# A change to a kernel

A Trainium2 kernel in Tile for eight cores. Each change is traced through the code before it is run; then its result is given, and at the end why.

## The inputs

From the reference program:

~~~python
kernel_name = 'mk_adj_preln_d1_adj_r2_568cc6'
_drawn_inputs = setup_float32
def setup_float32(seed: int=0):
    np.random.seed(seed)
    _w = jnp.asarray
    def _rec_inputs():
        import jax
        import jax.numpy as jnp
        _gk = jax.random.key(0)
        x = 7.22e-05 + 1 * jax.random.normal(jax.random.fold_in(_gk, 1), (4096, 256), jnp.float32)
        _a = jax.random.bernoulli(jax.random.fold_in(_gk, 2), 0.000488281, (4096, 4096))
        _a = jnp.logical_or(_a, jnp.eye(4096, dtype=bool))
        _af = _a.astype(jnp.float32)
        _af = _af * jax.random.uniform(jax.random.fold_in(_gk, 3), (4096, 4096), jnp.float32, 0.05, 1)
        adj = _af
        return (x, adj)
    x, adj = _rec_inputs()
    def _L0_gnn_setup():
        import jax, jax.numpy as jnp
        import numpy as np
        N = 8192
        F_IN = 256
        F_OUT = 256
        key = jax.random.key(0)
        k = jax.random.split(key, 6)
        h = jax.random.normal(k[0], (N, F_IN), dtype=jnp.float32)
        adj = jax.random.uniform(k[1], (N, N), dtype=jnp.float32)
        W_neigh = jax.random.normal(k[2], (F_OUT, F_IN), dtype=jnp.float32) * (1.0 / np.sqrt(F_IN))
        b_neigh = jax.random.normal(k[3], (F_OUT,), dtype=jnp.float32) * 0.01
        W_self = jax.random.normal(k[4], (F_OUT, F_IN), dtype=jnp.float32) * (1.0 / np.sqrt(F_IN))
        b_self = jax.random.normal(k[5], (F_OUT,), dtype=jnp.float32) * 0.01
        return {'h': h, 'adj': adj, 'W_neigh': W_neigh, 'b_neigh': b_neigh, 'W_self': W_self, 'b_self': b_self}
    _L0_gnn_all = _L0_gnn_setup()
    _L0_gnn_in = {k: v for k, v in _L0_gnn_all.items() if k in ('W_neigh', 'b_neigh', 'W_self', 'b_self')}
    del _L0_gnn_all
    return {'x': x, 'adj': adj, 'L0_gnn_W_neigh': _L0_gnn_in['W_neigh'], 'L0_gnn_b_neigh': _L0_gnn_in['b_neigh'], 'L0_gnn_W_self': _L0_gnn_in['W_self'], 'L0_gnn_b_self': _L0_gnn_in['b_self']}
def setup_float32(seed=0):
    import zlib
    import numpy as np
    out = dict(_drawn_inputs(seed))
    spreads = {}
    factors = {'L0_gnn_b_neigh': 8.0, 'L0_gnn_b_self': 8.0}
    for name, (base, spread) in spreads.items():
        noise = np.random.default_rng([zlib.crc32(name.encode()), seed]).standard_normal(out[name].shape)
        drawn = base * np.exp(spread * noise) if base else spread * noise
        out[name] = jnp.asarray(drawn.astype(out[name].dtype))
    for name, factor in factors.items():
        out[name] = (out[name] * factor).astype(out[name].dtype)
    return out
def setup_inputs():
    return {k: jnp.asarray(v).astype(jnp.bfloat16) for k, v in setup_float32(0).items()}
~~~

## The kernel

This version passes the check below.

~~~python
import concourse.bass as bass
import concourse.tile as tile
from concourse import mybir
from concourse.libnrt import PhysicalAddress, get_dma_mask_from_physical, logical_to_physical_core_id
from concourse.masks import make_identity
BF = mybir.dt.bfloat16
F32 = mybir.dt.float32
I32 = mybir.dt.int32
ALU = mybir.AluOpType
ACTF = mybir.ActivationFunctionType
ENG = mybir.EngineType
NR = 8
ND = 4
F = 256
RPC = 512
NB = RPC // 128
GW = 258
PW = 258
SYNC = mybir.DependencyInfo(mybir.DependencyClass.Sync, mybir.DependencyReason.DATA)
def input_shard_spec():
    return {"x": (("core_a", "core_b", "hbm"), None), "adj": (None, "core_a")}
def phys_of(arm, rank):
    base = arm.logical - arm.logical % NR
    return logical_to_physical_core_id(base + rank, arm.node_id_4 & 1, trn_type="TRN2")
def kernel(tc, ins, outs):
    nc = tc.nc
    x, adj = ins["x"], ins["adj"]
    wn, bn = ins["L0_gnn_W_neigh"], ins["L0_gnn_b_neigh"]
    ws, bs = ins["L0_gnn_W_self"], ins["L0_gnn_b_self"]
    out = outs[0]
    with (
        tc.sbuf_pool(name="const", bufs=1) as cp,
        tc.sbuf_pool(name="work", bufs=2) as wp,
        tc.psum_pool(name="pacc", bufs=4) as pacc,
        tc.psum_pool(name="pt", bufs=2) as ptp,
        tc.psum_pool(name="pm", bufs=2) as pmp,
        tc.manual_schedule(engines={ENG.PE, ENG.Activation, ENG.DVE, ENG.Pool, ENG.SP}),
    ):
        xk = cp.tile([128, NB, F], BF, name="xk")
        xv = x.rearrange("(I m e) f -> I m (e f)", I=2, e=2)
        wnat = [cp.tile([128, 2, F], BF, name=f"wnat{w}") for w in range(2)]
        nc.sync.dma_start(out=xk[:, 0], in_=xv[0, :, 0:F])
        nc.scalar.dma_start(out=wnat[0][:, 0], in_=wn[0:128])
        nc.sync.dma_start(out=wnat[0][:, 1], in_=wn[128:256])
        A = [[[cp.tile([128, 8, cols], BF, name=f"A{h}{I}{c}") for c in range(RPC // cols)] for I in range(2)]
             for h, cols in enumerate((RPC // 2, RPC))]
        for arm in tc.SwitchCoreId([ENG.SP]):
            rank = arm.logical % NR
            for h in range(2):
                for I in range(2):
                    row = (rank if h else (rank + ND) % NR) * RPC + 256 * I
                    for c, a in enumerate(A[h][I]):
                        cols = a.shape[2]
                        for p in range(ND):
                            col = p * RPC + c * cols
                            nc.sync.dma_start(out=a[32 * p:32 * p + 32], in_=adj[row:row + 256, col:col + cols].rearrange("(r g) k -> r g k", g=8))
        warm = cp.tile([128, 512], BF, name="warm")
        nc.vector.memset(warm[:], 0.0)
        idb = cp.tile([128, 128], BF, name="idb")
        make_identity(nc, idb[:])
        nc.gpsimd.dma_start(out=xk[:, 1], in_=xv[0, :, F:2 * F])
        nc.gpsimd.dma_start(out=xk[:, 2:4].rearrange("p e f -> p (e f)"), in_=xv[1])
        b2 = cp.tile([2, F], BF, name="b2")
        ones = cp.tile([2, 128], BF, name="ones")
        nc.vector.memset(ones[:], 1.0)
        GO = cp.tile([128, NB, GW], BF, name="GO")
        nc.gpsimd.memset(GO[:, :, F:GW], 1.0)
        nc.gpsimd.dma_start(out=wnat[1][:], in_=ws.rearrange("(b p) f -> p b f", p=128))
        for b, bias in enumerate((bn, bs)):
            nc.gpsimd.dma_start(out=b2[b:b + 1, :], in_=bias.rearrange("(o f) -> o f", o=1))
        PS = [cp.tile([128, PW], BF, name=f"PS{j}") for j in range(NB)]
        deg = cp.tile([128, NB], F32, name="deg")
        epst = cp.tile([128, 1], F32, name="epst")
        tiny = cp.tile([128, 1], F32, name="tiny")
        nc.vector.memset(epst[:], 1e-5)
        nc.scalar.activation(tiny[:], epst[:], ACTF.Sqrt)
        pwarm = pacc.tile([128, 512], F32, name="pwarm", tag="acc")
        def keep_warm(n, cols=512):
            for _ in range(n):
                nc.tensor.matmul(pwarm[:, 0:cols], lhsT=warm[:, 0:128], rhs=warm[:, 0:cols], start=True, stop=True)
        keep_warm(5)
        stats = cp.tile([128, NB, 6], F32, name="stats")
        mv = cp.tile([128, NB, 2], F32, name="mv")
        rstd = cp.tile([128, NB], F32, name="rstd")
        h = cp.tile([128, NB, F], BF, name="h")
        def stat(i):
            nc.vector.bn_stats(out=stats[:, i], in_=xk[:, i])
        def aggregate(i):
            nc.vector.bn_aggr(out=mv[:, i], in_=stats[:, i])
        def center(i, mean=None):
            mean = mv[:, i, 0:1] if mean is None else mean
            nc.vector.tensor_scalar(out=h[:, i], in0=xk[:, i], scalar1=mean, scalar2=0.0, op0=ALU.subtract, op1=ALU.max)
        def deviation(b, e=None):
            e = b + 1 if e is None else e
            nc.scalar.activation(rstd[:, b:e], mv[:, b:e, 1], ACTF.Sqrt, bias=epst[:], scale=1.0)
        def reciprocal_std(b, e=None):
            e = b + 1 if e is None else e
            nc.vector.reciprocal(rstd[:, b:e], rstd[:, b:e])
        wT = [cp.tile([128, 2, F], BF, name=f"wT{w}") for w in range(2)]
        def w_transpose(w, ob, evac=nc.scalar.copy):
            pw = pacc.tile([128, 2, 128], BF, name="pw", tag="acc")
            for fh in range(2):
                nc.tensor.transpose(pw[:, fh], wnat[w][:, ob, fh * 128:(fh + 1) * 128], idb[:])
            evac(wT[w][:, :, ob * 128:(ob + 1) * 128], pw[:])
        hT = cp.tile([128, 2, NB, 128], BF, name="hT")
        def h_transpose(i, evac=nc.scalar.copy):
            ph = ptp.tile([128, 2, 128], BF, name="ph", tag="t")
            for fh in range(2):
                nc.tensor.transpose(ph[:, fh], h[:, i, fh * 128:(fh + 1) * 128], idb[:])
            evac(hT[:, :, i], ph[:])
        def project(i, w, dst, pool=pmp, tag="m", parts=1):
            pg = pool.tile([128, F], F32, name="pg", tag=tag)
            for c in range(parts):
                cs = slice(c * F // parts, (c + 1) * F // parts)
                for fh in range(2):
                    nc.tensor.matmul(pg[:, cs], lhsT=hT[:, fh, i], rhs=wT[w][:, fh, cs], start=(fh == 0), stop=(fh == 1))
            nc.scalar.activation(dst, pg[:], ACTF.Copy, scale=rstd[:, i:i + 1])
        GM = [cp.tile([128, 4, GW], BF, name=f"GM{i}") for i in range(NB)]
        PT = [cp.tile([128, PW], BF, name=f"PT{j}") for j in range(NB)]
        OB = [[cp.tile([128, NR // n, F], BF, name=f"OB{j}{D}") for D in range(n)] for j, n in enumerate((1, 1, 1, 2))]
        with tc.collective(replica_groups=[list(range(NR))], shared_outs=[o[:] for o in GM + PT + sum(OB, [])], sems=NB + 2 + NB + 1 + 1) as cc:
            arrived_g, arrived_pt = cc.sems[0:NB], cc.sems[NB:NB + 2]
            arrived_ob = [cc.sems[6:7], cc.sems[7:8], cc.sems[8:9], cc.sems[9:11]]
            sent = cc.sems[11]
            def send_g(i):
                for arm in tc.SwitchCoreId([ENG.Pool]):
                    rank = arm.logical % NR
                    P = rank % ND
                    there = [PhysicalAddress.from_phys(phys_of(arm, rank - P + q)) for q in range(ND)]
                    def piece(u):
                        return ([GO[32 * u:32 * u + 32, i]],
                                [bass.Dst(GM[i][32 * P:32 * P + 32, u], rid=pa.rid, pnc=pa.pnc, write_sem=arrived_g[i].sem) for pa in there])
                    cc.remote_dma_fused([bass.RemoteDMATransfer(dma_engine_mask=0xFFFF, pieces=[piece(u) for u in range(4)])], local_sem=sent)
            AT = [[cp.tile([128, 8, 128], I32, name=f"AT{h}{i}") for i in range(NB)] for h in range(2)]
            def transpose_adj(h, i, I):
                parts = A[h][i // 2]
                src = parts[I if len(parts) == 2 else 0][:].bitcast(I32).rearrange("p (g e) (w c) -> p e w g c", e=2, c=32)[:, i % 2]
                if len(parts) == 1:
                    src = src[:, 4 * I:4 * I + 4]
                nc.vector.transpose(AT[h][i][:, 4 * I:4 * I + 4].rearrange("p w (r g) -> p w g r", g=4), src)
            selft = cp.tile([128, NB, F], F32, name="selft")
            def project_self(i):
                project(i, 1, selft[:, i], *((pmp, "m") if i >= 2 else (pacc, "acc")))
            mean0 = cp.tile([128, 1], F32, name="mean0")
            scaled = cp.tile([128, F], BF, name="scaled")
            nc.vector.tensor_scalar(out=scaled[:], in0=xk[:, 0], scalar1=1.0 / F, scalar2=0.0, op0=ALU.mult, op1=ALU.add, accum_out=mean0[:])
            center(0, mean0[:])
            w_transpose(0, 0)
            stat(0)
            aggregate(0)
            stat(1)
            h_transpose(0)
            w_transpose(0, 1, nc.vector.tensor_copy)
            keep_warm(2, 128)
            aggregate(1)
            deviation(0, 2)
            center(1)
            reciprocal_std(0, 2)
            project(0, 0, GO[:, 0, 0:F], parts=2)
            send_g(0)
            keep_warm(1, 128)
            stat(2)
            aggregate(2)
            h_transpose(1, nc.vector.tensor_copy)
            deviation(2)
            project(1, 0, GO[:, 1, 0:F])
            send_g(1)
            center(2)
            h_transpose(2)
            stat(3)
            reciprocal_std(2)
            aggregate(3)
            center(3)
            h_transpose(3)
            deviation(3)
            transpose_adj(0, 0, 0)
            project(2, 0, GO[:, 2, 0:F])
            send_g(2)
            for ob in range(2):
                w_transpose(1, ob)
            reciprocal_std(3)
            transpose_adj(0, 1, 0)
            for j, I in ((0, 1), (1, 1), (2, 0), (3, 0), (2, 1), (3, 1)):
                transpose_adj(0, j, I)
            for i in range(NB):
                cc.wait_inc(arrived_g[i], 64, acquire=[GM[i][:]])
            def mm(acc, h, j, i, first, last, cols=(0, GW - 1)):
                for u in range(4):
                    lw = AT[h][j][:, 4 * (i // 2) + u].bitcast(BF).rearrange("p (r e) -> p r e", e=2)[:, :, i % 2]
                    nc.tensor.matmul(acc[:], lhsT=lw, rhs=GM[i][:, u, cols[0]:cols[1]], start=(first and u == 0), stop=(last and u == 3))
            def send_partial(j):
                for arm in tc.SwitchCoreId([ENG.Pool]):
                    rank = arm.logical % NR
                    p1 = phys_of(arm, rank ^ ND)
                    pa = PhysicalAddress.from_phys(p1)
                    cc.remote_dma(PT[j][:], PS[j][:], remote_sem=arrived_pt[j // 2], pid=pa.pnc, routing_id=pa.rid, dma_engine_mask=get_dma_mask_from_physical(arm.pa.phys, p1), local_sem=sent)
            def partial(j, acc):
                nc.scalar.copy(PS[j][:, 0:F], acc[:, 0:F])
                d, hi, lo = deg[:, j:j + 1], PS[j][:, F:F + 1], PS[j][:, F + 1:F + 2]
                nc.scalar.activation(d, acc[:, F:F + 1], ACTF.Identity, bias=epst[:], scale=1.0)
                nc.scalar.copy(hi, d)
                nc.scalar.activation(lo, hi, ACTF.Identity, bias=d, scale=-1.0)
                send_partial(j)
            acc = [pacc.tile([128, GW - 1], F32, name="acc", tag="acc") for _ in range(2)]
            for i in range(NB):
                for j in range(2):
                    mm(acc[j], 0, j, i, i == 0, i == NB - 1)
                    if i == 0 and j == 0:
                        project(3, 0, GO[:, 3, 0:F])
                        send_g(3)
                    elif 2 * i + j <= NB:
                        project_self(2 * i + j - 1)
                    if i == 1 and j == 0:
                        pb = ptp.tile([128, F], F32, name="pb", tag="t")
                        nc.tensor.matmul(pb[:], lhsT=ones[:], rhs=b2[:], start=True, stop=True)
                        bsum = cp.tile([128, F], F32, name="bsum")
                        xb = cp.tile([128, NB, F], F32, name="xb")
                        nc.scalar.copy(bsum[:], pb[:])
                        for b in range(NB):
                            nc.gpsimd.tensor_tensor(out=xb[:, b], in0=xk[:, b], in1=bsum[:], op=ALU.add)
            partial(0, acc[0])
            partial(1, acc[1])
            acc = [pacc.tile([128, GW - 1], F32, name="acc", tag="acc") for _ in range(2)]
            for I in range(2):
                for j in range(2):
                    for i in (2 * I, 2 * I + 1):
                        mm(acc[j], 0, j + 2, i, i == 0, i == NB - 1)
                    if I == 1:
                        partial(j + 2, acc[j])
            for i in range(NB):
                nc.vector.tensor_tensor(out=selft[:, i], in0=selft[:, i], in1=xb[:, i], op=ALU.add)
            outv = out.rearrange("(r I m e) f -> I e m r f", r=NR, I=2, e=2)
            def divide(j, sums, recip, cols):
                t = wp.tile([128, F], BF, name="t")
                n = cols[1] - cols[0]
                c = slice(*cols)
                nc.vector.scalar_tensor_tensor(out=t[:, 0:n], in0=sums, scalar=recip, in1=selft[:, j, c], op0=ALU.mult, op1=ALU.add)
                nc.vector.tensor_tensor(out=OB[j][0][:, 0, c], in0=t[:, 0:n], in1=xk[:, j, c], op=ALU.max)
            def gather_sums(j, a):
                rd = wp.tile([128, 1], F32, name="rd")
                num = wp.tile([128, F], F32, name="num")
                nc.vector.tensor_tensor(out=rd[:], in0=a[:, F:F + 1], in1=pdeg[:, j:j + 1], op=ALU.add)
                nc.vector.tensor_tensor(out=num[:], in0=a[:, 0:F], in1=PT[j][:, 0:F], op=ALU.add)
                nc.vector.reciprocal(rd[:], rd[:])
                return num, rd
            def finish(j, a):
                if j < 2:
                    num, rd = gather_sums(j, a)
                else:
                    num, rd = a, wp.tile([128, 1], F32, name="rd")
                    nc.vector.reciprocal(rd[:], a[:, F:F + 1])
                divide(j, num[:, 0:F], rd[:], (0, F))
                deliver(j)
            def finish_aside(j, a):
                num, rd = gather_sums(j, a)
                nc.scalar.activation(num[:], num[:], ACTF.Copy, scale=rd[:])
                t = wp.tile([128, F], BF, name="t")
                nc.gpsimd.tensor_tensor(out=t[:], in0=num[:], in1=selft[:, j], op=ALU.add)
                for b, I in ((2, 0), (2, 1)):
                    transpose_adj(1, b, I)
                nc.vector.tensor_tensor(out=OB[j][0][:, 0], in0=t[:], in1=xk[:, j], op=ALU.max)
                deliver(j)
            def deliver(j, last=False):
                n = len(OB[j])
                for arm in tc.SwitchCoreId([ENG.Pool, ENG.SP]):
                    rank = arm.logical % NR
                    p0 = phys_of(arm, 0)
                    if rank == 0:
                        for D in range(n):
                            group = range(NR // n * D, NR // n * (D + 1))
                            got = sum(get_dma_mask_from_physical(phys_of(arm, r), p0).bit_count() for r in group if r)
                            cc.wait_inc(arrived_ob[j][D], got, acquire=[OB[j][D][:]])
                            nc.sync.dma_start(out=outv[j // 2, j % 2, :, group.start:group.stop], in_=OB[j][D][:])
                    else:
                        pa = PhysicalAddress.from_phys(p0)
                        D, slot = divmod(rank, NR // n)
                        cc.remote_dma(OB[j][D][:, slot], OB[j][0][:, 0], remote_sem=arrived_ob[j][D], pid=pa.pnc, routing_id=pa.rid,
                                      dma_engine_mask=get_dma_mask_from_physical(arm.pa.phys, p0), local_sem=sent)
                    if last:
                        total = NB * 16 + NB * 8 + (NB * get_dma_mask_from_physical(arm.pa.phys, p0).bit_count() if rank else 0)
                        cc.wait_inc(sent, total, acquire_for_writing=[GO[:]] + [p[:] for p in PS] + [o[:] for o in sum(OB, [])], block_collective=True)
            for h in range(2):
                cc.wait_inc(arrived_pt[h], 16, acquire=[PT[2 * h][:], PT[2 * h + 1][:]])
            pdeg = cp.tile([128, NB], F32, name="pdeg")
            own = [pacc.tile([128, GW - 1], F32, name="acc", tag="acc") for j in range(NB)]
            for j, I in ((0, 0), (0, 1), (1, 0), (1, 1)):
                transpose_adj(1, j, I)
            for j in range(2):
                nc.gpsimd.tensor_tensor(out=pdeg[:, j:j + 1], in0=PT[j][:, F:F + 1], in1=PT[j][:, F + 1:F + 2], op=ALU.add)
            for j in range(NB - 1):
                if j == 2:
                    nc.tensor.matmul(own[j][:], lhsT=idb[:], rhs=PT[j][:, 0:F + 1], start=True, stop=False)
                    nc.tensor.matmul(own[j][:, F:F + 1], lhsT=idb[:], rhs=PT[j][:, F + 1:F + 2], start=False, stop=False)
                for i in range(NB):
                    mm(own[j], 1, j, i, j < 2 and i == 0, i == NB - 1)
                if j == 0:
                    finish_aside(j, own[j])
                else:
                    finish(j, own[j])
                if j == 1:
                    for I in range(2):
                        transpose_adj(1, 3, I)
            j = NB - 1
            low, high = own[j], pmp.tile([128, F // 2 + 1], F32, name="high", tag="m")
            cut = F // 2
            nc.tensor.matmul(high[:], lhsT=idb[:], rhs=PT[j][:, cut:F + 1], start=True, stop=False)
            nc.tensor.matmul(high[:, F - cut:], lhsT=idb[:], rhs=PT[j][:, F + 1:F + 2], start=False, stop=False)
            for i in range(NB):
                mm(high, 1, j, i, False, i == NB - 1, (cut, F + 1))
            nc.tensor.matmul(low[:, 0:cut], lhsT=idb[:], rhs=PT[j][:, 0:cut], start=True, stop=False)
            for i in range(NB):
                mm(low[:, 0:cut], 1, j, i, False, i == NB - 1, (0, cut))
            rd = wp.tile([128, 1], F32, name="rd")
            nc.vector.reciprocal(rd[:], high[:, F - cut:])
            divide(j, high[:, 0:F - cut], rd[:], (cut, F))
            divide(j, low[:, 0:cut], rd[:], (0, cut))
            deliver(j, last=True)
~~~

## The check

Each version is built for the chip and then run in the instruction-level simulator with its race detector on. The run must end, and the outputs must be finite and agree with the reference within bounds. A version can fail by a data race, a semaphore race, a deadlock, NaN or inf, wrong values, a read of memory that it has not written, or a refusal by the build. The simulator fills memory that was never written with NaN and refuses most reads of bytes that still belong to an earlier tile. Tile gives a tile its slot at its first write; tiles of one tag take their slots in the order in which the code first writes them, while other ready work may be reordered; a deadlock over slots is found when the kernel is built.

## Change 1, to the kernel above

~~~diff
--- before.py
+++ after.py
@@ -42,30 +42,31 @@
         nc.sync.dma_start(out=xk[:, 0], in_=xv[0, :, 0:F])
         nc.scalar.dma_start(out=wnat[0][:, 0], in_=wn[0:128])
         nc.sync.dma_start(out=wnat[0][:, 1], in_=wn[128:256])
+        nc.scalar.dma_start(out=wnat[1][:], in_=ws.rearrange("(b p) f -> p b f", p=128))
         A = [[[cp.tile([128, 8, cols], BF, name=f"A{h}{I}{c}") for c in range(RPC // cols)] for I in range(2)]
              for h, cols in enumerate((RPC // 2, RPC))]
-        for arm in tc.SwitchCoreId([ENG.SP]):
-            rank = arm.logical % NR
-            for h in range(2):
-                for I in range(2):
-                    row = (rank if h else (rank + ND) % NR) * RPC + 256 * I
-                    for c, a in enumerate(A[h][I]):
-                        cols = a.shape[2]
-                        for p in range(ND):
-                            col = p * RPC + c * cols
-                            nc.sync.dma_start(out=a[32 * p:32 * p + 32], in_=adj[row:row + 256, col:col + cols].rearrange("(r g) k -> r g k", g=8))
+        def load_adj(engine, queue, parts):
+            for arm in tc.SwitchCoreId([engine]):
+                rank = arm.logical % NR
+                for h, I, c in parts:
+                    a = A[h][I][c]
+                    row, cols = (rank if h else (rank + ND) % NR) * RPC + 256 * I, a.shape[2]
+                    for p in range(ND):
+                        col = p * RPC + c * cols
+                        queue.dma_start(out=a[32 * p:32 * p + 32], in_=adj[row:row + 256, col:col + cols].rearrange("(r g) k -> r g k", g=8))
+        load_adj(ENG.SP, nc.sync, [(0, 0, 0), (0, 0, 1), (0, 1, 0), (1, 0, 0), (1, 1, 0)])
         warm = cp.tile([128, 512], BF, name="warm")
         nc.vector.memset(warm[:], 0.0)
         idb = cp.tile([128, 128], BF, name="idb")
         make_identity(nc, idb[:])
         nc.gpsimd.dma_start(out=xk[:, 1], in_=xv[0, :, F:2 * F])
         nc.gpsimd.dma_start(out=xk[:, 2:4].rearrange("p e f -> p (e f)"), in_=xv[1])
-        b2 = cp.tile([2, F], BF, name="b2")
-        ones = cp.tile([2, 128], BF, name="ones")
+        b2 = cp.tile([128, F], BF, name="b2")
+        ones = cp.tile([128, 128], BF, name="ones")
         nc.vector.memset(ones[:], 1.0)
+        nc.vector.memset(b2[:], 0.0)
         GO = cp.tile([128, NB, GW], BF, name="GO")
         nc.gpsimd.memset(GO[:, :, F:GW], 1.0)
-        nc.gpsimd.dma_start(out=wnat[1][:], in_=ws.rearrange("(b p) f -> p b f", p=128))
         for b, bias in enumerate((bn, bs)):
             nc.gpsimd.dma_start(out=b2[b:b + 1, :], in_=bias.rearrange("(o f) -> o f", o=1))
         PS = [cp.tile([128, PW], BF, name=f"PS{j}") for j in range(NB)]
@@ -114,6 +115,10 @@
                 cs = slice(c * F // parts, (c + 1) * F // parts)
                 for fh in range(2):
                     nc.tensor.matmul(pg[:, cs], lhsT=hT[:, fh, i], rhs=wT[w][:, fh, cs], start=(fh == 0), stop=(fh == 1))
+            if dst is None:
+                return pg
+            scale_rows(i, dst, pg)
+        def scale_rows(i, dst, pg):
             nc.scalar.activation(dst, pg[:], ACTF.Copy, scale=rstd[:, i:i + 1])
         GM = [cp.tile([128, 4, GW], BF, name=f"GM{i}") for i in range(NB)]
         PT = [cp.tile([128, PW], BF, name=f"PT{j}") for j in range(NB)]
@@ -139,47 +144,55 @@
                     src = src[:, 4 * I:4 * I + 4]
                 nc.vector.transpose(AT[h][i][:, 4 * I:4 * I + 4].rearrange("p w (r g) -> p w g r", g=4), src)
             selft = cp.tile([128, NB, F], F32, name="selft")
-            def project_self(i):
-                project(i, 1, selft[:, i], *((pmp, "m") if i >= 2 else (pacc, "acc")))
+            def self_product(i):
+                return project(i, 1, None, *((pmp, "m") if i >= 2 else (pacc, "acc")))
             mean0 = cp.tile([128, 1], F32, name="mean0")
             scaled = cp.tile([128, F], BF, name="scaled")
             nc.vector.tensor_scalar(out=scaled[:], in0=xk[:, 0], scalar1=1.0 / F, scalar2=0.0, op0=ALU.mult, op1=ALU.add, accum_out=mean0[:])
             center(0, mean0[:])
-            w_transpose(0, 0)
             stat(0)
             aggregate(0)
+            h_transpose(0, nc.vector.tensor_copy)
+            w_transpose(0, 0)
+            w_transpose(0, 1)
+            deviation(0)
+            keep_warm(2, 128)
             stat(1)
-            h_transpose(0)
-            w_transpose(0, 1, nc.vector.tensor_copy)
+            reciprocal_std(0)
+            project(0, 0, GO[:, 0, 0:F], parts=2)
+            send_g(0)
             keep_warm(2, 128)
             aggregate(1)
-            deviation(0, 2)
             center(1)
-            reciprocal_std(0, 2)
-            project(0, 0, GO[:, 0, 0:F], parts=2)
-            send_g(0)
-            keep_warm(1, 128)
             stat(2)
+            deviation(1)
+            reciprocal_std(1)
             aggregate(2)
             h_transpose(1, nc.vector.tensor_copy)
+            for ob in range(2):
+                w_transpose(1, ob)
+            center(2)
             deviation(2)
             project(1, 0, GO[:, 1, 0:F])
             send_g(1)
-            center(2)
             h_transpose(2)
             stat(3)
+            selfs = [self_product(0)]
+            aggregate(3)
             reciprocal_std(2)
-            aggregate(3)
             center(3)
             h_transpose(3)
-            deviation(3)
             transpose_adj(0, 0, 0)
             project(2, 0, GO[:, 2, 0:F])
             send_g(2)
-            for ob in range(2):
-                w_transpose(1, ob)
+            deviation(3)
+            selfs.append(self_product(1))
+            pb = ptp.tile([128, F], F32, name="pb", tag="t")
+            nc.tensor.matmul(pb[:], lhsT=ones[:], rhs=b2[:], start=True, stop=True)
+            selfs.append(self_product(2))
+            transpose_adj(0, 1, 0)
             reciprocal_std(3)
-            transpose_adj(0, 1, 0)
+            scale_rows(0, selft[:, 0], selfs[0])
             for j, I in ((0, 1), (1, 1), (2, 0), (3, 0), (2, 1), (3, 1)):
                 transpose_adj(0, j, I)
             for i in range(NB):
@@ -208,16 +221,16 @@
                     if i == 0 and j == 0:
                         project(3, 0, GO[:, 3, 0:F])
                         send_g(3)
-                    elif 2 * i + j <= NB:
-                        project_self(2 * i + j - 1)
-                    if i == 1 and j == 0:
-                        pb = ptp.tile([128, F], F32, name="pb", tag="t")
-                        nc.tensor.matmul(pb[:], lhsT=ones[:], rhs=b2[:], start=True, stop=True)
+                        load_adj(ENG.Pool, nc.gpsimd, [(0, 1, 1)])
                         bsum = cp.tile([128, F], F32, name="bsum")
                         xb = cp.tile([128, NB, F], F32, name="xb")
                         nc.scalar.copy(bsum[:], pb[:])
                         for b in range(NB):
                             nc.gpsimd.tensor_tensor(out=xb[:, b], in0=xk[:, b], in1=bsum[:], op=ALU.add)
+                        for b in (1, 2):
+                            scale_rows(b, selft[:, b], selfs[b])
+                    if i == 1 and j == 0:
+                        scale_rows(3, selft[:, 3], self_product(3))
             partial(0, acc[0])
             partial(1, acc[1])
             acc = [pacc.tile([128, GW - 1], F32, name="acc", tag="acc") for _ in range(2)]
~~~

### Trace

1. The hunks, in order.
 - Load hunk: the load of `wnat[1]` moves from the Pool queue to the Activation queue. The adjacency loads become `load_adj(engine, queue, parts)`. SP takes five of the `A[h][I][c]` tiles at the old place.
 - Bias hunk: `b2` and `ones` grow from 2 to 128 partitions, and a DVE memset of `b2` is added.
 - `project` hunk: with `dst=None` it returns its PSUM tile. `scale_rows` holds the ACT evacuation.
 - Prologue hunk: statistics, weight transposes and self products are reordered. `self_product` holds tiles of tags "acc" and "m", and `pb` (tag "t") moves earlier.
 - Loop hunk: at `i == 0 and j == 0` come `load_adj(ENG.Pool, nc.gpsimd, [(0, 1, 1)])`, the bias work and the scaling of self products 1 and 2. Self product 3 comes at `i == 1`.

2. Load coverage. `A` is built with `cols` 256 for h=0 and 512 for h=1, so `A[0][0]` and `A[0][1]` have two parts each, and `A[1][0]` and `A[1][1]` have one each. That makes six tiles.
 - The SP list is (0,0,0), (0,0,1), (0,1,0), (1,0,0), (1,1,0). The Pool list is (0,1,1). Together they name each tile exactly once.
 - Within one tile, p runs 0 to 3. For (0,1,1), `col = p * 512 + 256`, the width is 256, the destination is partitions 32p to 32p+31, and the row is `((rank + 4) % 8) * 512 + 256`. These are the addresses of the removed nest.
 - Nothing is lost by address. What remains is when the sixth load is written in the program.

3. `wnat[1]`. The load `nc.scalar.dma_start(out=wnat[1][:], ...)` fills both blocks, and `w_transpose(1, ob)` reads it later in the code. Tile orders the read after the write. The load neither casts nor transposes. The Trainium skill puts plain loads on SP or ACT, so the issuing engine is legal.

4. Bias. `nc.vector.memset(b2[:], 0.0)` precedes the two DMAs into rows 0 and 1, so Tile orders them as a write after a write. The matmul contracts 128 rows of ones against `b2`, whose rows 2 to 127 are zero. Its value is bn + bs, as with K=2. The free bytes per partition of both tiles are unchanged.

5. Are the statistics ready before their readers? `aggregate(0)` precedes `deviation(0)`, then comes `reciprocal_std(0)`, then `project(0, ...)`. For block 1, `aggregate(1)`, `deviation(1)` and `reciprocal_std(1)` precede `project(1, ...)`. For block 2, `deviation(2)` and `reciprocal_std(2)` precede `project(2, ...)`. For block 3, `reciprocal_std(3)` is written before `project(3, ...)` in the loop. `h_transpose(i)` follows `center(i)` each time. All four chains hold.

6. Can the held PSUM tiles block? The engines run in code order.
 - Tag "acc", four slots: pwarm 0, pw 1, pw 2, pw 3, pw 1, self0 2, self1 0, acc[0] 3, acc[1] 1. The reuse of slot 0 by self1 needs the end of `pwarm`, whose last use `keep_warm(2, 128)` is earlier on PE. `acc[0]` needs a `pw` that has been evacuated. The second `acc` pair takes 2 and 0, after `scale_rows(0, ...)` and `scale_rows(1, ...)`, both written earlier.
 - Tag "m", two slots: project0, project1, project2, self2, project3, self3. project3 needs project2 scaled, which is earlier. self3 takes the slot of project3, which is scaled at `i == 0`, before `i == 1`.
 - Tag "t": `pb` follows ph3 and needs ph2 evacuated, which `h_transpose(2)` does.
 - No cycle is found among the slots. Live tiles hold separate banks.

7. Operands of the self products. `self_product(0)` needs `hT[:, :, 0]` and `wT[1]`. Both transposes of `wT[1]` are written before it, and `self_product(1)` and `self_product(2)` come after their `h_transpose`. `scale_rows` is defined before any call. `selfs[1]` and `selfs[2]` are scaled at `i == 0`, well before DVE reads `selft`.

8. Who reads `A[0][1][1]`, and when? `transpose_adj(h, i, I)` takes `parts = A[h][i // 2]` and `src = parts[I if len(parts) == 2 else 0]`.
 - For (0, 0, 0) it reads `A[0][0][0]`, and for (0, 1, 1) `A[0][0][1]`. For (0, 2, 0) and (0, 3, 0) it reads `A[0][1][0]`. All three are loaded by SP at the top.
 - The last two trips of `for j, I in ((0, 1), (1, 1), (2, 0), (3, 0), (2, 1), (3, 1))` have `i // 2 = 1` and `I = 1`, so the source is `A[0][1][1]`.
 - That loop is written before `for i in range(NB): cc.wait_inc(arrived_g[i], ...)`. The only load of the tile is inside the later `mm` loop, after `send_g(3)`.

9. Could something still hold those two transposes until the Pool load has landed? Tile takes a read's dependency from accesses already traced. At trip (2, 1) no writer of `A[0][1][1]` exists, so no wait on a DMA can be attached. The later load becomes a write after a read, ordered behind the transposes. DVE runs in the code's order too. No other tile shares the bytes as a source of data: `cp` has one slot per name. The read therefore finds bytes that were never written, on every core and every schedule.

10. Consequence. The transposes would put the unwritten fill into `AT[0][2][:, 4:8]` and `AT[0][3][:, 4:8]`, which `mm` takes as `lhsT` for i = 2 and 3. NaN would follow in the partial sums, but the read comes first. Because the late DMA is ordered after the readers, this is not an unordered race.

11. Weighing. The PSUM holdings, bias, statistics and coverage by address hold. The one fault is certain: `transpose_adj(0, 2, 1)` precedes the only write of its source tile. The forecast is a read of memory never written, met before any NaN reaches an output. A refusal by the build over the tile without a prior write is a lesser possibility.

Verdict before the run: it reads memory that it has not written, or goes out of bounds (chance of passing: 3 in 100).

### Result

The version read memory that it had not written, or went out of bounds.

~~~text
concourse.bass_interp.WorkerFailure: Worker process crashed during simulation: 1 (exit code 1), 2 (exit code 1), 3 (exit code 1), 4 (exit code 1), 5 (exit code 1), 6 (exit code 1), 7 (exit code 1), 8 (exit code 1)
Worker 1 raised RuntimeError: Attempt to read data for sbuf tensor A011_121 (id: 12) accessed memory that's uninitialized
(The other workers' errors are in this exception's `raised`, and on stderr.)
~~~

## Trying a fix

Steps 8 to 10 found it: the message's A011 is `A[0][1][1]`, read by trips (2, 1) and (3, 1). All eight workers exited; worker 1's text is printed, with id 12 and suffix 121 as labels. The Pool load must be written before that loop.

~~~diff
--- before.py
+++ after.py
@@ -186,4 +186,5 @@
             project(2, 0, GO[:, 2, 0:F])
             send_g(2)
+            load_adj(ENG.Pool, nc.gpsimd, [(0, 1, 1)])
             deviation(3)
             selfs.append(self_product(1))
@@ -222,5 +223,4 @@
                         project(3, 0, GO[:, 3, 0:F])
                         send_g(3)
-                        load_adj(ENG.Pool, nc.gpsimd, [(0, 1, 1)])
                         bsum = cp.tile([128, F], F32, name="bsum")
                         xb = cp.tile([128, NB, F], F32, name="xb")
~~~

Written after `send_g(2)`, the four Pool loads precede both transposes, so Tile makes those reads wait for the data. The load stays on Pool and once only. It needs nothing that DVE computes later, so no cycle arises: `send_g(2)` depends on `reciprocal_std(2)`, written earlier. Tile sizes and PSUM slots do not change. The remaining risk is a fault in the reordered prologue that the early stop hid. Chance of passing: 90 in 100.

The patched version passed the check.

The run confirms that the load written before its readers ends the fault, though not on a chip, and that the reordered prologue hid no second one. The patch cures it, but Pool now issues four loads ahead of `send_g(3)`. "The Pool load must be written before that loop" is too strict: trips (2, 1) and (3, 1) could instead move behind the load, ahead of the i = 2 matmuls of blocks 2 and 3, the first to read what they write.

## Why change 1 failed

By the rule that step 9 states, Tile takes the dependencies of an access from the accesses to the same bytes that the code writes before it: a load written after its readers becomes a write that follows reads, and the readers wait for no load.

In the first kernel the SP nest, with the loads of all six tiles, is written before any adjacency transpose, so each transpose waits for its load.

A chip would be harmed too, though this was not run: by the code, the transposes would pass stale bytes into `AT` and the sums.

The trace in hindsight. The forecast was right. Step 8 decided it by running the index arithmetic and placing the load after its readers; step 9 gave the missing dependency. The result settles step 11's doubt about a build refusal: the version was built and stopped in simulation.

Step 6's finding for tag "acc" holds with `pwarm` in slot 0 and four `pw` tiles: the second `acc` pair takes the slots that self0 and self1 leave. The patched version keeps that allocation and passed.

To carry over. When a change moves a load to a later place in a Tile kernel, resolve the index expression of every reader of that tile and check that each reader is still written after the load; Tile cannot order a read behind a write the code has not yet reached.
